# A change to a kernel

A Trainium2 kernel in raw Bass. Each change is traced through the code before it is run; then its result is given, and at the end why.

## The inputs

The reference program's inputs, by name, type and shape:

~~~text
x: float32 [32, 128, 128]
ctx_1024: float32 [32, 128, 128]
mask_1x1xSxS2_ik0: int32 [1, 1, 128, 128]
L0_attn_Wq: float32 [128, 128]
L0_attn_bq: float32 [128]
L0_attn_Wk: float32 [32, 128]
L0_attn_bk: float32 [32]
L0_attn_Wv: float32 [32, 128]
L0_attn_bv: float32 [32]
L0_attn_Wo: float32 [128, 128]
L0_attn_bo: float32 [128]
L0_xattn_w_q: float32 [128, 128]
L0_xattn_b_q: float32 [128]
L0_xattn_w_k: float32 [128, 128]
L0_xattn_b_k: float32 [128]
L0_xattn_w_v: float32 [128, 128]
L0_xattn_b_v: float32 [128]
L0_xattn_w_o: float32 [128, 128]
L0_xattn_b_o: float32 [128]
L0_ffn_sg_w: float32 [256, 128]
L0_ffn_su_w: float32 [256, 128]
L0_ffn_sd_w: float32 [128, 256]
L0_ffn_router_w: float32 [8, 128]
L0_ffn_routing_bias: float32 [8]
L0_ffn_wg: float32 [8, 256, 128]
L0_ffn_wu: float32 [8, 256, 128]
L0_ffn_wd: float32 [8, 128, 256]
L1_attn_Wq: float32 [1024, 128]
L1_attn_Wk: float32 [1024, 128]
L1_attn_Wv: float32 [1024, 128]
L1_attn_Wo: float32 [128, 1024]
L1_attn_rel_bias: float32 [32, 16]
L1_xattn_Wq: float32 [128, 128]
L1_xattn_bq: float32 [128]
L1_xattn_Wk: float32 [128, 128]
L1_xattn_bk: float32 [128]
L1_xattn_Wv: float32 [128, 128]
L1_xattn_bv: float32 [128]
L1_xattn_Wo: float32 [128, 128]
L1_xattn_bo: float32 [128]
L1_ffn_router_w: float32 [128, 8]
L1_ffn_w1: float32 [8, 128, 128]
L1_ffn_w2: float32 [8, 128, 128]
L1_ffn_shared_gate_up: float32 [128, 256]
L1_ffn_shared_down: float32 [128, 128]
L1_ffn_shared_gate_w: float32 [128, 1]
~~~

## The kernel

This version passes the check below. Parts that the changes do not touch are left out, as marked.

~~~python
from contextlib import ExitStack
from dataclasses import dataclass
from typing import Callable
import numpy as np
import concourse.bass as bass
from concourse import mybir
ALU = mybir.AluOpType
ACT = mybir.ActivationFunctionType
AX = mybir.AxisListType
F32 = mybir.dt.float32
F32R = mybir.dt.float32r
BF16 = mybir.dt.bfloat16
I32 = mybir.dt.int32
B, S, D = 32, 128, 128
H, HD = 16, 8
G = 2
NG = B // G
GT = G * S
RING = 4
# ... lines 20 to 23 left out
ROWS = sum(hi - lo for lo, hi in WINDOWS) * HD
HALVES = 2
HH = H // HALVES
BASE = 64
TILE, SLOT = 32, 16
SHIFT = 2
FA, SA, LA, MA, VA = 5, 4, 3, 3, 3
EPS = 1e-5
class At:
    STEPS = G * RING
    def __init__(self, reg, k):
        self.reg, self.k = reg, k
    def batch(self, mul, add=0):
        if self.reg is None:
            return self.k * mul + add
        return self.reg * (self.STEPS * mul) + (self.k * mul + add)
    def group(self, mul, add=0):
        if self.reg is None:
            return (self.k // G) * mul + add
        return self.reg * (self.STEPS // G * mul) + ((self.k // G) * mul + add)
    def turn(self, mul, add=0, ahead=0):
        k = (self.k + ahead) // self.STEPS + add
        return mul * k if self.reg is None else self.reg * mul + mul * k
    def pair(self, mul, ahead=0, add=0):
        k = (self.k // G + ahead) // 2 + add
        return mul * k if self.reg is None else self.reg * (self.STEPS // G // 2 * mul) + mul * k
    def has(self, lo, hi):
        return self.reg is not None or lo <= self.k <= hi
def need(engine, semaphore, value):
    if isinstance(value, int) and value <= 0:
        return
    engine.wait_ge(semaphore, value)
# ... lines 56 to 58 left out
class Semaphores:
# ... lines 60 to 75 left out
    def clear(self):
        with self.nc.Block() as block:
            @block.gpsimd
            def _(pool):
# ... lines 80 to 91 left out
def steps(engine, emit, first, loops, last):
    k = first
    for loop_from, loop_to in loops:
        for k in range(k, loop_from):
            emit(At(None, k))
        with engine.Fori(0, (loop_to - loop_from) // At.STEPS) as i:
            for k in range(loop_from, loop_from + At.STEPS):
                emit(At(i, k))
        k = loop_to
    for k in range(k, last + 1):
        emit(At(None, k))
def joined_steps(engine, lead, lead_emit, emit, first, loops, last, handed=None, ask=0):
# ... lines 104 to 123 left out
class Ahead:
    def __init__(self):
        self.lead = None
    def steps(self):
        return range(self.lead.first, self.lead.begun)
class Prepare:
    LATE = 2
    PIECES = 4
    def __init__(self, splits=(), folds=(), by_rel=None):
        self.splits, self.folds, self.by_rel = splits, folds, by_rel
    def cuts(self, n):
        at = [n * i // self.PIECES for i in range(self.PIECES + 1)]
# ... lines 136 to 150 left out
    def spread_bias(self, engine, by_rel_stored):
        source, by_rel_dram, _ = self.by_rel
        copies = KVH * S // D
        engine.dma_start(by_rel_dram.ap().rearrange("h (p i) r -> (h p) i r", i=copies), source[:].unsqueeze(1).to_broadcast([D, copies, RELS])).then_inc(by_rel_stored, 16)
    def load_bias(self, sp, by_rel_stored, bias_loaded):
        _, by_rel_dram, bias = self.by_rel
# ... lines 157 to 160 left out
    def take_hi(self, nc, act, i, early_loaded, late_loaded, hi_made):
# ... lines 162 to 165 left out
        whole, hi, _ = self.split_pieces()[i]
# ... lines 167 to 171 left out
    def fold(self, nc, pool, i, folds_loaded, fold_step):
        staging, _, halves, total, factor = self.folds[i]
# ... lines 174 to 182 left out
class Norm:
    SLOTS = 8
    def __init__(self, nc, ctx):
        def sb(label, shape):
            return ctx.enter_context(nc.sbuf_tensor(label, shape, F32))
        self.stats = sb("norm_stats", [S, self.SLOTS, 6])
        self.moments = sb("norm_moments", [S, self.SLOTS, 2])
        self.var_eps = sb("norm_var_eps", [S, self.SLOTS])
# ... lines 191 to 201 left out
    def finish(self, nc, pool, slot, batch, n, var_ready, count, finished, step=None, moments=None, var_eps=None):
        ring, these, plain = slice(slot, slot + n), bass.ds(batch, n), slice(0, n)
        moments, var_eps = moments or self.moments, var_eps or self.var_eps
        if step in (None, 0):
            nc.gpsimd.tensor_tensor(var_eps[:, ring], moments[:, ring, 1], self.eps[:, plain], ALU.add).then_inc(var_ready, 1)
        if step in (None, 1):
            nc.gpsimd.tensor_tensor(self.mean[:, these], moments[:, ring, 0], self.one[:, plain], ALU.mult)
        if step in (None, 2):
            pool.wait_ge(var_ready, count)
            nc.gpsimd.tensor_tensor(self.rstd[:, these], var_eps[:, ring], self.minus_half[:, plain], ALU.pow).then_inc(finished, 1)
# ... lines 212 to 218 left out
class Opening:
    PIECES = (0, 4, 8, 16, 24, 32)
    def __init__(self, nc, sem, ctx, a, x_sb, norm, ident, identb, by_rel):
        def sb(label, shape, dt=F32):
            return ctx.enter_context(nc.sbuf_tensor(f"load_{label}", shape, dt))
        self.a, self.x_sb, self.norm, self.ident, self.identb, self.by_rel = a, x_sb, norm, ident, identb, by_rel
# ... lines 225 to 229 left out
        self.stats, self.moments, self.var_eps = sb("stats", [S, B, 6]), sb("moments", [S, B, 2]), sb("var_eps", [S, B])
        self.ident_step, self.stats_taken, self.moments_ready = sem("ident_step"), sem("stats_taken"), sem("moments_ready")
        self.var_ready, self.rstd_ready = sem("var_ready"), sem("rstd_ready")
# ... lines 233 to 239 left out
    def load_x(self, sp, i):
        these = self.batches(i)
        part = slice(these.start, these.stop)
# ... lines 243 to 246 left out
    def place_ones(self, engine, QK):
        engine.wait_ge(self.ones_ready, 1)
        for p in range(RING):
            for half in range(HALVES):
                at = half * BASE + ROWS
                engine.dma_start(QK[p][at:at + SHIFT, 1], self.ones[:]).then_inc(self.ones_placed, 16)
    def make_ident(self, nc, pool):
        ident, ident_step = self.ident, self.ident_step
# ... lines 255 to 261 left out
    def finish(self, nc, pool, i):
        these = self.batches(i)
        pool.wait_ge(self.moments_ready, i + 1)
        self.norm.finish(nc, pool, these.start, these.start, len(these), self.var_ready, i + 1, self.rstd_ready, None, self.moments, self.var_eps)
# ... lines 266 to 287 left out
def head_attention(nc, sem, name, x_sb, norm, ident, identb, QK, layers, mask, scale, prepare, opening, make_lead, staging, make_follow, handed):
    with ExitStack() as ctx:
        tiles = ExitStack()
        def sb(label, shape, dt=F32):
            return tiles.enter_context(nc.sbuf_tensor(f"{name}_{label}", shape, dt))
        def psum(label, shape, dt=F32):
            return tiles.enter_context(nc.psum_tensor(f"{name}_{label}", shape, dt))
# ... lines 295 to 300 left out
        lead = None if make_lead is None else make_lead(tiles, ps_max, ps_exp, ps_pv, ps_out, ps_xv, ps_qk)
        NL = len(layers)
        NB_ALL, NG_ALL = NL * B, NL * NG
        kv_src = [source for _, source in layers]
        wq, wk, wv, wo = ([sb(f"w{c}{i}", [D, D]) for i in range(NL)] for c in "qkvo")
        bq, bk, bv = ([sb(f"b{c}{i}", [D, 1]) for i in range(NL)] for c in "qkv")
        bo = [sb(f"bo{i}", [S, D]) for i in range(NL)]
        xn = sb("xn", [S, G, D])
        xnT = [sb(f"xnT{p}", [D, GT]) for p in range(RING)]
# ... lines 310 to 338 left out
        moments_ready, var_ready, rstd_ready = sem("moments_ready"), sem("var_ready"), sem("rstd_ready")
# ... lines 340 to 343 left out
        xn_ready = sem("xn_ready")
# ... lines 345 to 347 left out
        qk_made = sem("qk_made")
        qk_ready = sem("qk_ready")
        v_made = sem("v_made")
        v_ready = sem("v_ready")
# ... lines 352 to 367 left out
        o_ready = sem("o_ready")
# ... lines 369 to 372 left out
        x_done = sem("x_done")
# ... lines 374 to 377 left out
        FIRST, LAST = -2 * FA - 1, NB_ALL + 2
        LOOPS = [(i * B + 4, i * B + (20 if NL > 1 else 12)) for i in range(NL)]
# ... lines 380 to 394 left out
        def slot(t, ahead=0):
# ... lines 396 to 417 left out
        def sp_program(sp):
# ... lines 419 to 435 left out
            def emit(t):
                if t.has(1 - MA, NB_ALL - MA):
# ... lines 438 to 441 left out
                    for half in range(HALVES):
                        at = half * BASE + ROWS
# ... lines 444 to 652 left out
        def act_program(act):
# ... lines 654 to 662 left out
            def emit(t):
                now, nxt, prev = t.has(0, NB_ALL - 1), t.has(1 - MA, NB_ALL - MA), t.has(1, NB_ALL)
                front = t.k % 2 == 0 and t.has(-2 * FA, 2 * NG_ALL - 2 - 2 * FA)
# ... lines 666 to 733 left out
        def pe_program(pe):
# ... lines 735 to 739 left out
            def take_banks(t):
                if t.k == FIRST:
                    pe.wait_ge(lead.qk_ready, 2 * NG)
                if t.k == -MA:
                    pe.wait_ge(lead.biased, B)
                if t.k == 0:
                    pe.wait_ge(lead.pT_ready, B)
                    pe.wait_ge(lead.v_ready, NG)
                if t.k == 1:
                    pe.wait_ge(lead.o_ready, B)
                    pe.wait_ge(lead.x_done, B)
# ... lines 751 to 783 left out
            def values(t, u):
                p, j = (t.k - 1) // G % RING, (t.k - 1) % G
                half, heads = heads_of(u ^ 1)
                if u == 0:
                    pe.wait_ge(v_ready, t.group(1, 0) if t.k % 2 == 0 else t.group(1, 1))
                    need(pe, o_ready, t.batch(1, -1))
                pe.wait_ge(exp_done, t.batch(UNITS, -UNITS + u + 1))
                for i, h in enumerate(heads):
                    at = half * HH + h
# ... lines 793 to 796 left out
            def transpose_x(t):
                pe.wait_ge(xn_ready, t.group(1, FA + 1))
# ... lines 799 to 802 left out
            def project_qk(t):
# ... lines 804 to 807 left out
                if kv_src[of] is not None:
                    pe.wait_ge(kv_loaded[p], t.turn(16, 1 - of * NG // RING, 2 * FA))
# ... lines 810 to 813 left out
                nc.tensor.matmul(ps_qk[:, 1, :], wk[of][:], kv_of(t, FA)[p][:], start=True, stop=True).then_inc(qk_made, 1)
# ... lines 815 to 834 left out
            def turn_o(t):
                pe.wait_ge(o_ready, t.batch(1, 0))
                need(pe, x_done, t.batch(1, -1))
                nc.tensor.transpose(ps_out[:, 0, :], o_tok[:].rearrange("s h d -> s (h d)"), ident[:]).then_inc(oT_made, 1)
# ... lines 839 to 842 left out
            def emit(t):
                even = t.k % 2 == 0
                now, nxt, prev = t.has(0, NB_ALL - 1), t.has(1 - MA, NB_ALL - MA), t.has(1, NB_ALL)
                front = even and t.has(-2 * FA, 2 * NG_ALL - 2 - 2 * FA)
# ... lines 847 to 871 left out
                if opening is not None and t.reg is None and t.k == FIRST + 6:
                    opening.multiply_table(nc, pe, ps_pv[:, 0:RELS])
                if t.reg is None:
                    if t.k == NB_ALL - 3:
                        pe.wait_ge(max_taken, UNITS * NB_ALL)
                        pe.wait_ge(v_ready, NG_ALL)
                    for j in FRONTS.get(t.k, ()):
                        follow.pe_front(pe, Turn(None, j))
            joined_steps(pe, lead, lead and lead.pe, emit, FIRST, LOOPS, LAST, handed)
# ... lines 881 to 885 left out
RELS = 2 * S
BUCKETS = 32
@dataclass
class Lead:
    pool: Callable
# ... lines 891 to 896 stand in the diff
    join: int
    begun: int
    rstd_ready: object
    qk_ready: object
    biased: object
    pT_ready: object
    v_ready: object
# ... lines 904 to 916 stand in the diff
    E = sb("E", [S, KVH, S])
    sums = sb("sums", [S, KVH])
    recip = sb("recip", [S, KVH])
    probs = sb("probs", [S, KVH, S])
    probsT = sb("probsT", [S, KVH, S])
# ... lines 922 to 927 left out
    ps_k, ps_q = bank_k, bank_q
    moments_ready, var_ready, rstd_ready, turns_pool = sem("moments_ready"), sem("var_ready"), sem("rstd_ready"), sem("turns_pool")
    xn_ready, xT_made, xT_ready = sem("xn_ready"), sem("xT_made"), sem("xT_ready")
    qk_made, qk_ready, v_made, v_ready = sem("qk_made"), sem("qk_ready"), sem("v_made"), sem("v_ready")
    scored, biased, max_ready, exp_done = sem("scored"), sem("biased"), sem("max_ready"), sem("exp_done")
    recip_ready, probs_ready = sem("recip_ready"), sem("probs_ready")
# ... lines 934 to 941 stand in the diff
        pool = nc.gpsimd
        if t.reg is None and t.k == FIRST:
            pool.sem_inc(rstd_ready, norm.SLOTS // G)
        if t.k % 2 == 1 and t.has(3, B + 1):
            pool.wait_ge(moments_ready, t.group(1, 0))
            apart(pool, t, turns_pool)
            norm.finish(nc, pool, (t.k - 3) % norm.SLOTS, t.group(G, -G), G, var_ready, t.group(1, 0), rstd_ready)
    dve = nc.vector
    def normalise(t):
        need(dve, xT_made, t.group(1, FG + 1))
        for j in range(G):
            last = norm.normalise(nc, xn[:, j, :], x_sb, t.group(G, (FG + 1) * G + j))
        last.then_inc(xn_ready, 1)
    def dve_step(t):
# ... lines 956 to 962 left out
        if t.has(-AHEAD, B - 1 - AHEAD):
            p = (t.k + AHEAD) % 2
            dve.wait_ge(scored, t.batch(1, AHEAD + 1))
            need(dve, exp_done, t.batch(1, AHEAD - 1))
            nc.vector.tensor_tensor(scores[p][:], ps_scores[:, :, 0:2 * S].rearrange("q r (j k) -> q r j k", j=2), bias[:], ALU.add).then_inc(biased, 1)
            dve.wait_ge(biased, t.batch(1, AHEAD + 1))
            nc.vector.tensor_reduce(neg_max[p][:], scores[p][:].rearrange("q r j k -> q (r j) k"), AX.X, ALU.max, negate=True).then_inc(max_ready, 1)
        if t.has(0, B - 1):
            dve.wait_ge(pv_done, t.batch(1, 1))
            need(dve, y_made, t.batch(1, 0))
            nc.vector.tensor_copy(oT[:], ps_o[:, 0:2, :]).then_inc(o_ready, 1)
        if not even and t.has(-2 * FG - 1, 2 * NG - 2 * FG - 3):
            normalise(t)
        if t.has(0, B - 1):
            dve.wait_ge(y_made, t.batch(1, 1))
            xb = row(x_sb, t.batch(1, 0))
            nc.vector.tensor_tensor(xb, ps_xy[:, GT:GT + D], xb, ALU.add).then_inc(x_done, 1)
        if t.has(1, B):
            dve.wait_ge(x_done, t.batch(1, 0))
            apart(dve, t, turns_dve)
            norm.take_stats(nc, x_sb, (t.k - 1) % norm.SLOTS, t.batch(1, -1)).then_inc(stats_taken, 1)
        if even and t.has(2, B):
            dve.wait_ge(stats_taken, t.batch(1, 0))
            apart(dve, t, turns_dve)
            dve.wait_ge(rstd_ready, t.group(1, 0))
# ... lines 988 to 990 left out
            last.then_inc(moments_ready, 1)
    act = nc.scalar
    def act_step(t):
        now = t.has(0, B - 1)
        front = t.k % 2 == 0 and t.has(-2 * FG, 2 * NG - 2 - 2 * FG)
        if now:
            act.wait_ge(pT_made, t.batch(1, 1))
            need(act, pv_done, t.batch(1, 0))
            nc.scalar.copy(probsT[:], ps_pT[:]).then_inc(pT_ready, 1)
        if front:
            act.wait_ge(xT_made, t.group(1, FG + 1))
            need(act, qk_made, t.group(2, 0))
            need(act, v_made, t.group(1, 0))
            nc.scalar.copy(xnT[par(t, 2 * FG)][:], ps_xy[:, 0:GT]).then_inc(xT_ready, 1)
# ... lines 1005 to 1010 left out
        if front:
            for i, (dst, src) in enumerate(((Q, ps_q), (K, ps_k))):
                act.wait_ge(qk_made, t.group(2, 2 * FG + i + 1))
                if i == 0:
                    need(act, scored, t.batch(1, 0))
                nc.scalar.copy(dst[par(t, 2 * FG)][:], src[:]).then_inc(qk_ready, 1)
        if t.k % 2 == 1 and t.has(-1, 2 * NG - 3):
            act.wait_ge(v_made, t.group(1, 2))
            need(act, pv_done, t.batch(1, -1))
            nc.scalar.copy(V[par(t, 1)][:], ps_v[:]).then_inc(v_ready, 1)
    pe = nc.tensor
    def pe_step(t):
        even = t.k % 2 == 0
        now = t.has(0, B - 1)
        front = even and t.has(-2 * FG, 2 * NG - 2 - 2 * FG)
# ... lines 1026 to 1031 left out
        if t.has(-AHEAD, B - 1 - AHEAD):
            p, b = par(t, AHEAD), (t.k + AHEAD) % G
            pe.wait_ge(qk_ready, t.group(2, 2 * ((t.k % G + AHEAD) // G) + 2))
# ... lines 1035 to 1041 left out
        if front:
            pe.wait_ge(xn_ready, t.group(1, FG + 1))
# ... lines 1044 to 1046 left out
            last.then_inc(xT_made, 1)
        if now:
            p, b = par(t), t.k % G
            pe.wait_ge(pT_ready, t.batch(1, 1))
            pe.wait_ge(v_ready, t.group(1, 1))
            need(pe, o_ready, t.batch(1, 0))
# ... lines 1053 to 1057 left out
        if front:
            pe.wait_ge(xT_ready, t.group(1, FG + 1))
            need(pe, qk_ready, t.group(2, 2 * FG))
            for weight, dst in ((wq, ps_q), (wk, ps_k)):
                for j in range(2):
                    last = nc.tensor.matmul(dst[:, j, :], weight[:, j * 128:(j + 1) * 128], xnT[par(t, 2 * FG)][:], start=True, stop=True)
                last.then_inc(qk_made, 1)
        if not even and t.has(-1, 2 * NG - 3):
            pe.wait_ge(xT_ready, t.group(1, 2))
            need(pe, v_ready, t.group(1, 1))
            for b in range(G):
                last = nc.tensor.matmul(ps_v[:, b, :], xnT[par(t, 1)][:, b * S:(b + 1) * S], wv[:], start=True, stop=True)
            last.then_inc(v_made, 1)
        if now:
            pe.wait_ge(o_ready, t.batch(1, 1))
            need(pe, x_done, t.batch(1, 0))
# ... lines 1074 to 1080 stand in the diff
EXP = 8
SLOTS = 16
CHUNKS = (
    [(None, True)] * 2 + [(e, True) for e in range(EXP) for _ in range(2)],
    [(e, False) for e in range(EXP)] + [(EXP, True)],
)
class Turn(At):
    STEPS = 2
# ... lines 1089 to 1100 left out
class Follow:
    sp_start: Callable
    sp_clear: Callable
    sp_tables: Callable
# ... lines 1105 to 1118 left out
def experts(nc, sem, name, x_sb, norm, ident, QK, w, small, matrices, layer, out, ctx, normed, over):
# ... lines 1120 to 1125 left out
    GATES = 2 if n_up == C else 3
    HB = 3 if n_up == C else 6
    LAG = HB // 3 + 2
    def sb(label, shape, dt=F32, stack=ctx):
        return stack.enter_context(nc.sbuf_tensor(f"{name}_{label}", shape, dt))
# ... lines 1131 to 1147 left out
    xn = [spare[0][:, p].rearrange("s (a d) -> s a d", a=MG) for p in range(2)]
    xnT = [spare[1][:, p] for p in range(2)]
# ... lines 1150 to 1154 left out
    xn_ready, xT_made, xnT_ready, xh_ready = sem("xn_ready"), sem("xT_made"), sem("xnT_ready"), sem("xh_ready")
# ... lines 1156 to 1158 left out
    def psum(label, shape):
        return ctx.enter_context(nc.psum_tensor(f"{name}_{label}", shape, F32))
# ... lines 1161 to 1170 left out
    ps_xT = ps_y
# ... lines 1172 to 1178 left out
    stats_taken, moments_ready = sem("stats_taken"), sem("moments_ready")
    var_ready, rstd_ready = sem("var_ready"), sem("rstd_ready")
# ... lines 1181 to 1183 left out
    AHEAD = GATES
    HEAD_ROWS = 2
    share_head, x_stored = sem("share_head"), sem("x_stored")
    FIRST, LAST, LOOP_FROM, LOOP_TO = -1, NMG + 1, 3, NMG - 1
    both = [c for c in range(C) if chunks[c][0] is not None and chunks[c][1]]
# ... lines 1189 to 1205 left out
    def wait_lo(engine, t, c, group=0):
# ... lines 1207 to 1242 left out
    def pool_front(pool, t):
        if t.k == -1:
            pool.sem_inc(xl_ready, 1)
        if t.has(0, NMG - 1):
            pool.wait_ge(xh_ready, t.batch(1, 2))
            tokens = bass.ds(t.batch(MT), MT)
            nc.gpsimd.tensor_tensor(xl[:, tokens], xnT[t.k % 2], xh[:, tokens].bitcast(F32), ALU.subtract).then_inc(xl_ready, 1)
    def pool_rest(pool):
        pool_front(pool, Turn(None, NMG - 1))
        over(pool)
        def emit(t):
            for c, (row, up) in enumerate(chunks):
                if not is_last and c in NORM_C and t.has(2, NMG + 1):
                    step = NORM_C.index(c)
                    if step == 0:
                        pool.wait_ge(moments_ready, t.batch(1, -1))
# ... lines 1259 to 1457 left out
    def act_rest(act):
# ... lines 1459 to 1476 left out
        def emit(t):
            now, prev = t.has(0, NMG - 1), t.has(1, NMG)
            for c in range(C):
# ... lines 1480 to 1485 left out
                if prev and c == EVAC_C + LAG - 1:
                    act.wait_ge(down_done, t.batch(C, 0))
                    need(act, y_turned, t.batch(1, 0))
                    nc.scalar.copy(yT[:], ps_y[:, (t.k - 1) % 2, :]).then_inc(y_copied, 1)
# ... lines 1490 to 1494 left out
    def pe_front(pe, t):
# ... lines 1496 to 1498 left out
        if t.has(0, NMG - 1):
            pe.wait_ge(xn_ready, t.batch(1, 1))
# ... lines 1501 to 1505 left out
            last.then_inc(xT_made, 1)
# ... lines 1507 to 1580 left out
W = S
HALF_B = B // 2
# ... lines 1583 to 1586 left out
def sparse_experts(nc, sem, name, x_sb, norm, ident, QK, w, small, matrices, ctx, normed, over, blank, ahead):
    def sb(label, shape, dt=F32, stack=ctx):
        return stack.enter_context(nc.sbuf_tensor(f"{name}_{label}", shape, dt))
    def psum(label, shape):
        return ctx.enter_context(nc.psum_tensor(f"{name}_{label}", shape, F32))
# ... lines 1592 to 1594 left out
    xnT = [sb(f"xnT{p}", [D, MT]) for p in range(2)]
# ... lines 1596 to 1603 left out
    before, ones = sb("before", [S, S], BF16), sb("ones", [S, S], BF16)
    above = tables[:, 0:COUNTS]
    earlier = tables[:, COUNTS:COUNTS + EXP * EXP].rearrange("s (e i) -> s e i", e=EXP)
    starts = tables[:, COUNTS + EXP * EXP:COUNTS + EXP * EXP + PER_HALF]
    spare = [q[:, 0].rearrange("r h t -> r (h t)").bitcast(F32).rearrange("r (p c) -> r p c", p=2) for q in QK]
    xn = [spare[g // 2][:, g % 2].rearrange("s (a d) -> s a d", a=MG) for g in range(NMG)]
# ... lines 1610 to 1624 left out
    xs = [sb(f"xs{p}", [S, D]) for p in range(RING)]
    rh = [sb(f"rh{p}", [D, W], F32R) for p in range(3)]
    rl = [sb(f"rl{p}", [D, W], F32R) for p in range(3)]
# ... lines 1628 to 1630 left out
    stats, moments, var_eps = sb("stats", [S, B, 6]), sb("moments", [S, B, 2]), sb("var_eps", [S, B])
# ... lines 1632 to 1634 left out
    ps_xT = psum("ps_xT", [D, 2, MT])
# ... lines 1636 to 1639 left out
    ps_logits = ps_y0[:].rearrange("s (b e) -> s b e", e=SLOTS)
    ps_where = [ps_xT[:, h, 0:(HALF_B + 1) * EXP].rearrange("s (b e) -> s b e", e=EXP) for h in range(2)]
    small_loaded, preset, blanked, cleared = sem("small_loaded"), sem("preset"), sem("blanked"), sem("cleared")
    xn_ready, xT_made, xnT_ready, xh_ready, xl_ready = sem("xn_ready"), sem("xT_made"), sem("xnT_ready"), sem("xh_ready"), sem("xl_ready")
# ... lines 1644 to 1647 left out
    rT_made, rh_ready, rl_ready = sem("rT_made"), sem("rh_ready"), sem("rl_ready")
    first_done, act_ready, hidden_ready, hT_made = sem("first_done"), sem("act_ready"), sem("hidden_ready"), sem("hT_made")
    hi_ready, lo_ready, last_done, half_added, y_out = sem("hi_ready"), sem("lo_ready"), sem("last_done"), sem("half_added"), sem("y_out")
    y_stored = [sem(f"y_stored{p}") for p in range(RING)]
    loaded = [sem.keep(f"gathered{p}") for p in range(GATHERS)]
    mixed, stats_taken, moments_ready, var_ready, rstd_ready = sem("mixed"), sem("stats_taken"), sem("moments_ready"), sem("var_ready"), sem("rstd_ready")
    SHARED = 32
    ROUTED = 2 * PER_HALF
    UNITS_ALL = B + ROUTED
    TURN_IN, LAG, TURN_H = 5, 3, 1
# ... lines 1658 to 1664 stand in the diff
        return u if u < SHARED else u - ROUTED
    def unit_of(b):
        return b if b < SHARED else b + ROUTED
    def exists(u):
# ... lines 1669 to 1674 stand in the diff
    def stored_of(u):
        return (u - SHARED) // RING + 1
    def half(h, n):
        return slice(h * n // 2, (h + 1) * n // 2)
    def sp_start(sp):
# ... lines 1680 to 1693 left out
    def sp_rest(sp):
        over(sp)
        for u in range(SHARED - 8, UNITS_ALL + 1):
            n = u + 8
            if exists(n) and routed(n):
                sp.wait_ge(scattered[half_of(n)], 16 * 2 * HALF_B)
                need(sp, rT_made, n - SHARED - RING + 1)
                sp.dma_start(xs[n % RING][:], rows_of(xs_dram, n)).then_inc(xs_loaded[n % RING], 16)
            n = u - 1
            if exists(n) and routed(n):
                sp.wait_ge(y_out, n + 1)
                sp.dma_start(rows_of(y_dram, n), y_sb[n % RING][:]).then_inc(y_stored[n % RING], 16)
    def pool_front(pool, t):
        if t.k == -1:
            pool.sem_inc(xl_ready, 1)
        if t.has(0, NMG - 1):
            pool.wait_ge(xh_ready, t.batch(1, 2))
# ... lines 1711 to 1716 stand in the diff
        for h in range(2):
            pool.wait_ge(placed, h + 1)
            pool.wait_ge(xn_ready, NMG // 2 * (h + 1))
            for b in range(h * HALF_B, (h + 1) * HALF_B):
                if b == 2:
                    pool_front(pool, Turn(None, NMG - 1))
                if b > h * HALF_B:
                    pool.wait_ge(scattered[h], 16 * 2 * (b - h * HALF_B))
                for choice in range(2):
                    pool.indirect_dma_start(xs_dram[h], bass.IndirectOffsetOnAxis(index[:, choice, b:b + 1], 0), xn[b // MG][:, b % MG, :], None).then_inc(scattered[h], 16)
        for h in range(2):
            for p in range(RING):
# ... lines 1729 to 1734 stand in the diff
                for choice in range(2):
# ... lines 1736 to 1747 stand in the diff
            for j in range(MG):
                last = norm.normalise(nc, xn[t.k + 1][:, j, :], x_sb, t.batch(MG, MG + j))
            last.then_inc(xn_ready, 1)
    step = 0
    def did(ins):
# ... lines 1753 to 1756 left out
    def per_token(v):
        return v.unsqueeze(2).to_broadcast([S, HALF_B, EXP])
    def route_logits(dve, h):
        these = half(h, B)
        dve.wait_ge(logits_made, 1 + (h + 1) * NMG // 2)
        nc.vector.tensor_tensor(logits[:, these], ps_logits[:, these, 0:EXP], router_bias[:, 0:EXP].unsqueeze(1).to_broadcast([S, HALF_B, EXP]),
                                ALU.add).then_inc(squashed, 1)
    def route_find(dve, h, choice):
# ... lines 1765 to 1770 left out
        did(nc.vector.tensor_tensor(hit[:, these], hit[:, these], rank[:].unsqueeze(1).to_broadcast([S, HALF_B, EXP]), ALU.mult))
# ... lines 1772 to 1779 left out
    def route_count(dve, h):
        these = half(h, B)
        nc.vector.tensor_tensor(many[:, h, 0:HALF_B, :], chosen[:, 0, these], chosen[:, 1, these], ALU.add).then_inc(marked, 1)
# ... lines 1783 to 1823 left out
    def dve_rest(dve):
# ... lines 1825 to 1829 left out
            nc.vector.tensor_tensor(hidden[u % 3][:], act_out[u % 3][:], ps_gu[:, u % 2, F:], ALU.mult).then_inc(hidden_ready, 1)
        def take_lo(u):
            dve.wait_ge(hi_ready, u + 1)
            need(dve, last_done, u - 2)
            nc.vector.tensor_tensor(hT_lo[u % 3][:], ps_hT[:, u % 2, 0:F], hT_hi[u % 3][:].bitcast(F32), ALU.subtract).then_inc(lo_ready, 1)
        def take_x_lo(u):
# ... lines 1836 to 1842 stand in the diff
            to = y_sb[u % RING][:] if routed(u) else row(x_sb, batch_of(u))
            if routed(u):
                need(dve, y_stored[u % RING], 16 * (stored_of(u) - 1))
                nc.vector.tensor_copy(to, high).then_inc(half_added, 1)
            else:
                nc.vector.tensor_tensor(to, high, to, ALU.add).then_inc(half_added, 1)
            dve.wait_ge(half_added, u + 1)
            nc.vector.tensor_tensor(to, low, to, ALU.add).then_inc(y_out, 1)
        def mix(b):
            dve.wait_ge(y_out, unit_of(b) + 1)
            for choice in range(2):
                n = 2 * b + choice
                dve.wait_ge(loaded[n % GATHERS], 16 * (n // GATHERS + 1))
                if choice == 1:
                    dve.wait_ge(mixed, n)
                nc.vector.scalar_tensor_tensor(row(x_sb, b), gathered[n % GATHERS][:], weight[:, choice, b:b + 1], row(x_sb, b), ALU.mult, ALU.add).then_inc(mixed, 1)
            dve.wait_ge(mixed, 2 * b + 2)
            nc.vector.bn_stats(stats[:, b, :], row(x_sb, b)).then_inc(stats_taken, 1)
            dve.wait_ge(stats_taken, b + 1)
            nc.vector.bn_aggr(moments[:, b, :], stats[:, b, :]).then_inc(moments_ready, 1)
        for u in range(FIRST, LAST + 1):
# ... lines 1864 to 1881 left out
            if u == SECOND["mark1"]:
                route_mark(dve, 1, 1)
                route_count(dve, 1)
            if u == SECOND["place"]:
                route_place(dve, 1)
            if u == SECOND["map"]:
# ... lines 1888 to 1903 stand in the diff
        if t.k == -1:
            act.sem_inc(xnT_ready, 1)
            act.sem_inc(xh_ready, 1)
        if t.has(0, NMG - 1):
            act.wait_ge(xT_made, t.batch(1, 1))
            need(act, logits_made, t.batch(1, 0))
            need(act, xl_ready, t.batch(1, 0))
            nc.scalar.copy(xnT[t.k % 2][:], ps_xT[:, t.k % 2, :]).then_inc(xnT_ready, 1)
            nc.scalar.copy(xh[:, bass.ds(t.batch(MT), MT)], ps_xT[:, t.k % 2, :]).then_inc(xh_ready, 1)
# ... lines 1913 to 1918 left out
    def act_rest(act):
# ... lines 1920 to 1924 left out
        def take_hi(u):
            act.wait_ge(hT_made, u + 1)
            need(act, last_done, u - 2)
            nc.scalar.copy(hT_hi[u % 3][:], ps_hT[:, u % 2, 0:F]).then_inc(hi_ready, 1)
        def take_x_hi(u):
# ... lines 1930 to 1936 stand in the diff
            if exists(u + TURN_H):
                take_hi(u + TURN_H)
            if exists(u + TURN_IN) and routed(u + TURN_IN):
                take_x_hi(u + TURN_IN)
            if u == FIRST:
# ... lines 1942 to 1949 stand in the diff
            pe.wait_ge(small_loaded, 48)
            pe.sem_inc(logits_made, 1)
        if t.has(0, NMG - 1):
            pe.wait_ge(xn_ready, t.batch(1, 1))
            need(pe, xh_ready, t.batch(1, 0))
            for j in range(MG):
                last = nc.tensor.transpose(ps_xT[:, t.k % 2, j * S:(j + 1) * S], xn[t.k][:, j, :], ident[:])
            last.then_inc(xT_made, 1)
        if t.has(1, NMG):
# ... lines 1959 to 1961 left out
            for j in range(MG):
                last = nc.tensor.matmul(ps_logits[:, bass.ds(t.batch(MG, j - MG), 1), :].rearrange("s a e -> s (a e)"),
                                        xnT[(t.k - 1) % 2][:, j * S:(j + 1) * S], router[:], start=True, stop=True)
            last.then_inc(logits_made, 1)
    def pe_rest(pe):
        over(pe)
        expert = {}
        def first_products(u):
            if routed(u):
                n = u - SHARED
# ... lines 1972 to 1975 left out
                pe.wait_ge(rl_ready, n + 1)
# ... lines 1977 to 1987 left out
        def turn_h(u):
            pe.wait_ge(hidden_ready, u + 1)
            need(pe, lo_ready, u - 1)
            for c in range(2):
                last = nc.tensor.transpose(ps_hT[:, u % 2, c * W:(c + 1) * W], hidden[u % 3][:, c * 128:(c + 1) * 128], ident[:])
            last.then_inc(hT_made, 1)
        def last_products(u):
            pe.wait_ge(lo_ready, u + 1)
            need(pe, y_out, u - 1)
# ... lines 1997 to 1999 left out
            for c in range(2):
                at = bass.ds(expert[u] * 2 + c, 1) if routed(u) else slice(c, c + 1)
                both = down[:, at].rearrange("f a p d -> f (a p d)")
                these = slice(c * W, (c + 1) * W)
                nc.tensor.matmul(out, hT_hi[u % 3][:, these], both, start=c == 0, stop=False, skip_group_check=True)
                last = nc.tensor.matmul(out, hT_lo[u % 3][:, these], both, start=False, stop=c == 1, skip_group_check=True)
            last.then_inc(last_done, 1)
# ... lines 2007 to 2017 stand in the diff
            rows = many[:, h].rearrange("s b e -> s (b e)")
            nc.tensor.matmul(ps_where[h].rearrange("s b e -> s (b e)"), before[:], rows, start=True, stop=False, skip_group_check=True)
            for b in range(HALF_B):
                last = nc.tensor.matmul(ps_where[h][:, b + 1:, :], ones[:], many[:, h, b, :].unsqueeze(1).to_broadcast([S, HALF_B - b, EXP]),
                                        start=False, stop=b == HALF_B - 1, skip_group_check=True)
            last.then_inc(counted, 1)
        for u in range(FIRST, LAST + 1):
# ... lines 2025 to 2031 left out
                turn_in(u + TURN_IN)
            if u == FIRST:
                count(0)
                pe_front(pe, Turn(None, NMG - 1))
            if u == FIRST + 1:
# ... lines 2037 to 2044 stand in the diff
def decoder(nc, a, out):
    scale = HD ** -0.5
    with ExitStack() as ctx:
        def sb(stack, label, shape, dt=F32):
            return stack.enter_context(nc.sbuf_tensor(label, shape, dt))
        x_sb = sb(ctx, "x_sb", [S, B, D])
        norm = Norm(nc, ctx)
        ident, identb = sb(ctx, "ident", [D, D]), sb(ctx, "identb", [D, D], BF16)
        bias = sb(ctx, "bias", [S, 2, 2, S])
        QK = [sb(ctx, f"QK{p}", [D, 2, HH, GT], BF16) for p in range(RING)]
        sems, first_sems, ahead = Semaphores(nc), Semaphores(nc), Ahead()
        finished, handed = nc.alloc_semaphore("finished"), nc.alloc_semaphore("handed")
        def heads(sem, name, layers, mask, prepare, opening, make_lead, staging, make_follow):
            names = ("q", "k", "v", "o", "bq", "bk", "bv", "bo")
            return head_attention(nc, sem, name, x_sb, norm, ident, identb, QK, [({c: a[f"{layer}_{c}"] for c in names}, kv) for layer, kv in layers],
                           mask, scale, prepare, opening, make_lead, staging, make_follow, None if make_lead is None else handed)
        def counts(layer):
            n = len(CHUNKS[layer])
            return {"gate": n, "up": sum(up for _, up in CHUNKS[layer]), "down": n}
        def matrices(stack, layer):
            if layer == 0:
                n = (EXP + 1) * 2
                return [*(sb(stack, f"experts0_gate_up_{part}", [128, 2 * n, 128], F32R) for part in ("hi", "lo")), sb(stack, "experts0_down", [128, n, 2, 128], F32R)]
# ... lines 2068 to 2082 left out
        def mixture(sem, layer, small, made):
            name = f"experts{layer}"
            def follow(stack, normed, over, blank):
                w = {c: a[f"{name}_{c}"] for c in ("router", "router_bias", "rank")}
                if layer == 0:
                    w["tables"] = a[f"{name}_tables"]
                    return sparse_experts(nc, sem, name, x_sb, norm, ident, QK, w, small, made, stack, normed, over, blank, ahead)
                return experts(nc, sem, name, x_sb, norm, ident, QK, w, small, made, layer, out, stack, normed, over)
            return follow
        with ExitStack() as shared:
            folded = [sb(shared, f"shared1_{c}", [D, FEAT]) for c in "qkvo"]
            with ExitStack() as first:
                made = matrices(first, 0)
                small = router_tiles(first, 0)
                with ExitStack() as staging:
                    by_rel = sb(staging, "by_rel", [D, RELS])
                    by_rel_dram = nc.dram_tensor("by_rel_dram", (KVH, S, RELS), F32)
# ... lines 2100 to 2103 left out
                    opening = Opening(nc, first_sems.stage("load"), staging, a, x_sb, norm, ident, identb, by_rel)
# ... lines 2105 to 2108 left out
            with ExitStack() as second:
                made = matrices(second, 1)
                small = router_tiles(second, 1)
                with ExitStack() as staging:
                    shared_sem = sems.stage("shared1")
                    def lead(stack, *banks):
                        ahead.lead = shared_heads(nc, shared_sem, "shared1", x_sb, norm, ident, folded, bias, stack, *banks)
                        first_sems.release()
                        return ahead.lead
                    late = heads(sems.stage("cross1"), "cross1", (("cross1", a["ctxT"]),), (a["mask"], a["maskT"]), Prepare(splits(staging, 1, made)), None,
                          lead, staging, mixture(sems.stage("experts1"), 1, small, made))
        with nc.Block() as block:
            @block.sync
            def _(sp):
# ... lines 2123 to 2127 left out
            def _(pool):
# ... lines 2129 to 2135 left out
            def _(dve):
# ... lines 2137 to 2140 left out
            def _(act):
# ... lines 2142 to 2145 left out
            def _(pe):
# ... lines 2147 to 2166 left out
def layout(i):
# ... lines 2168 to 2180 left out
    def padded(*columns):
        m = np.zeros((columns[0].shape[0], SLOTS), np.float32)
        at = 0
# ... lines 2184 to 2225 left out
~~~

## The check

Each version is built for the chip and then run in the instruction-level simulator with its race detector on. The run must end, and the outputs must be finite and agree with the reference within bounds. A version can fail by a data race, a semaphore race, a deadlock, NaN or inf, wrong values, a read of memory that it has not written, or a refusal by the build. The simulator fills memory that was never written with NaN and refuses most reads of bytes that still belong to an earlier tile.

## Change 1, to the kernel above

~~~diff
--- before.py
+++ after.py
@@ -891,6 +891,8 @@
     dve: Callable
     act: Callable
     pe: Callable
+    act_early: Callable
+    pe_early: Callable
     first: int
     loops: list
     last: int
@@ -904,13 +906,13 @@
     o_ready: object
     x_done: object
 def shared_heads(nc, sem, name, x_sb, norm, ident, folded, bias, ctx, bank_scores, bank_pT_v, bank_o, bank_xy, bank_k, bank_q):
-    def sb(label, shape, dt=F32):
-        return ctx.enter_context(nc.sbuf_tensor(f"{name}_{label}", shape, dt))
+    def sb(label, shape, dt=F32, side="left"):
+        return ctx.enter_context(nc.sbuf_tensor(f"{name}_{label}", shape, dt, side=side))
     wq, wk, wv, wo = folded
-    xn = sb("xn", [S, G, D])
-    xnT = [sb(f"xnT{p}", [D, GT]) for p in range(RING)]
-    Q = [sb(f"Q{p}", [128, 2, GT]) for p in range(RING)]
-    K = [sb(f"K{p}", [128, 2, GT]) for p in range(RING)]
+    xn = sb("xn", [S, G, D], side="right")
+    xnT = [sb(f"xnT{p}", [D, GT], side="right") for p in range(RING)]
+    Q = [sb(f"Q{p}", [128, 2, GT], side="right") for p in range(RING)]
+    K = [sb(f"K{p}", [128, 2, GT], side="right") for p in range(RING)]
     V = [sb(f"V{p}", [S, G, FEAT]) for p in range(RING)]
     scores = [sb(f"scores{p}", [S, 2, 2, S]) for p in range(2)]
     neg_max = [sb(f"neg_max{p}", [S, KVH]) for p in range(2)]
@@ -934,8 +936,8 @@
     pT_made, pT_ready = sem("pT_made"), sem("pT_ready")
     pv_done, o_ready, y_made, x_done = sem("pv_done"), sem("o_ready"), sem("y_made"), sem("x_done")
     stats_taken, turns_dve = sem("stats_taken"), sem("turns_dve")
-    FG, AHEAD = 3, 3
-    FIRST, LAST, LOOPS = -2 * FG - 1, B + 1, [(8, 16)]
+    FG, AHEAD, BEGUN = 3, 3, 14
+    FIRST, LAST, LOOPS = -2 * FG - 1, B + 1, [(BEGUN, BEGUN + At.STEPS)]
     def par(t, off=0):
         return ((t.k + off) // G) % RING
     def pool_step(t):
@@ -1074,7 +1076,29 @@
             for j in range(2):
                 last = nc.tensor.matmul(ps_xy[:, GT:GT + D], oT[:, j, :], wo[:, j * D:(j + 1) * D], start=j == 0, stop=j == 1)
             last.then_inc(y_made, 1)
-    return Lead(pool_step, dve_step, act_step, pe_step, FIRST, LOOPS, LAST, 2 * NG - 2 * FG - 1, 8, rstd_ready, qk_ready, biased, pT_ready, v_ready, o_ready, x_done)
+    def act_early(front, part):
+        if part == 0:
+            act.wait_ge(xT_made, front + 1)
+            nc.scalar.copy(xnT[front][:], ps_k[:, 0, :]).then_inc(xT_ready, 1)
+        else:
+            act.wait_ge(qk_made, 2 * front + part)
+            nc.scalar.copy((Q, K)[part - 1][front][:], ps_k[:]).then_inc(qk_ready, 1)
+    def pe_early(front, part):
+        if part == 0:
+            pe.wait_ge(xn_ready, front + 1)
+            need(pe, qk_ready, 2 * front)
+            for b in range(G):
+                last = nc.tensor.transpose(ps_k[:, 0, b * S:(b + 1) * S], xn[:, b, :], ident[:])
+            last.then_inc(xT_made, 1)
+        else:
+            if part == 1:
+                pe.wait_ge(xT_ready, front + 1)
+            else:
+                pe.wait_ge(qk_ready, 2 * front + 1)
+            for j in range(2):
+                last = nc.tensor.matmul(ps_k[:, j, :], (wq, wk)[part - 1][:, j * 128:(j + 1) * 128], xnT[front][:], start=True, stop=True)
+            last.then_inc(qk_made, 1)
+    return Lead(pool_step, dve_step, act_step, pe_step, act_early, pe_early, FIRST, LOOPS, LAST, 2 * NG - 2 * FG - 1, BEGUN, rstd_ready, qk_ready, biased, pT_ready, v_ready, o_ready, x_done)
 MG = 4
 NMG = B // MG
 MT = MG * S
@@ -1658,7 +1682,8 @@
     FIRST, LAST = -LAG, UNITS_ALL
     SECOND = {"logits": 0, "squash": 1, "find0": 3, "mark0": 4, "find1": 5, "mark1": 6, "count": 7, "place": 8, "map": 10}
     MIX_FROM, MIX_EACH = SHARED + PER_HALF + 6, 2
-    MIX_LAST = LAST + 1
+    LEAD_UNIT, LEAD_ALONE, LEAD_MIX = UNITS_ALL - 15, -3, -2
+    LEAD_FRONT, ONE_TURN = (LEAD_UNIT, LEAD_UNIT + 6), LEAD_UNIT
     def routed(u):
         return SHARED <= u < SHARED + ROUTED
     def batch_of(u):
@@ -1669,6 +1694,9 @@
         return 0 <= u < UNITS_ALL
     def half_of(u):
         return (u - SHARED) // PER_HALF
+    def xT_of(u):
+        n = u - SHARED
+        return ps_xT[:, 0 if u >= ONE_TURN else n % 2, 0:W]
     def rows_of(dram, u):
         j = (u - SHARED) % PER_HALF
         return dram[half_of(u)][j * W:(j + 1) * W]
@@ -1711,6 +1739,9 @@
             tokens = bass.ds(t.batch(MT), MT)
             nc.gpsimd.tensor_tensor(xl[:, tokens], xnT[t.k % 2][:], xh[:, tokens].bitcast(F32), ALU.subtract).then_inc(xl_ready, 1)
     def pool_rest(pool):
+        def finish(i):
+            pool.wait_ge(moments_ready, norm.SLOTS * (i + 1))
+            norm.finish(nc, pool, norm.SLOTS * i, norm.SLOTS * i, norm.SLOTS, var_ready, i + 1, rstd_ready, None, moments, var_eps)
         over(pool)
         ahead.lead.pool(At(None, ahead.steps()[0]))
         pool.wait_ge(cleared, 32 * CLEARS)
@@ -1729,6 +1760,8 @@
                 last = max(u for u in range(SHARED, SHARED + (h + 1) * PER_HALF) if u % RING == p)
                 pool.wait_ge(y_stored[p], 16 * stored_of(last))
             for b in range(h * HALF_B, (h + 1) * HALF_B):
+                if b == h * HALF_B + 12:
+                    finish(2 * h)
                 for n in range(2 * b - 2, 2 * b):
                     if n >= 0:
                         pool.wait_ge(loaded[n % GATHERS], 16 * (n // GATHERS + 1))
@@ -1736,12 +1769,12 @@
                     n = 2 * b + choice
                     need(pool, mixed, n - GATHERS + 1)
                     pool.indirect_dma_start(gathered[n % GATHERS][:], None, y_dram[h], bass.IndirectOffsetOnAxis(index[:, choice, b:b + 1], 0)).then_inc(loaded[n % GATHERS], 16)
-            for i in range(2 * h, 2 * h + 2):
-                pool.wait_ge(moments_ready, norm.SLOTS * (i + 1))
-                norm.finish(nc, pool, norm.SLOTS * i, norm.SLOTS * i, norm.SLOTS, var_ready, i + 1, rstd_ready, None, moments, var_eps)
-        pool.wait_ge(rstd_ready, 4)
+            if h == 0:
+                finish(1)
         for k in ahead.steps()[1:]:
             ahead.lead.pool(At(None, k))
+        finish(3)
+        pool.wait_ge(rstd_ready, 4)
     def dve_front(dve, t):
         if t.has(-1, NMG - 2):
             normed(dve, t.k + 1)
@@ -1836,7 +1869,7 @@
             n = u - SHARED
             dve.wait_ge(rh_ready, n + 1)
             need(dve, first_done, u - 2)
-            nc.vector.tensor_tensor(rl[n % 3][:], ps_xT[:, n % 2, 0:W], rh[n % 3][:].bitcast(F32), ALU.subtract).then_inc(rl_ready, 1)
+            nc.vector.tensor_tensor(rl[n % 3][:], xT_of(u), rh[n % 3][:].bitcast(F32), ALU.subtract).then_inc(rl_ready, 1)
         def take_out(u):
             dve.wait_ge(last_done, u + 1)
             high, low = ps_y[u % 2][:, 0:D], ps_y[u % 2][:, D:2 * D]
@@ -1888,16 +1921,18 @@
                 route_map(dve, 1)
             if (u - MIX_FROM) % MIX_EACH == 0 and 0 <= u - MIX_FROM < MIX_EACH * HALF_B:
                 mix((u - MIX_FROM) // MIX_EACH)
-            if 0 <= u - MIX_LAST <= LAST - MIX_LAST:
-                mix(HALF_B + u - MIX_LAST)
+            if u == LEAD_FRONT[0]:
+                dve.wait_ge(rstd_ready, 1)
+                ahead.lead.dve(At(None, -7))
+            if u == LEAD_FRONT[1]:
+                ahead.lead.dve(At(None, -5))
         dve.wait_ge(rstd_ready, 2)
-        left = list(range(HALF_B + LAST - MIX_LAST + 1, B))
-        for k in ahead.steps():
+        for k in range(LEAD_ALONE, ahead.steps().stop):
+            if k == 9:
+                dve.wait_ge(rstd_ready, 3)
             ahead.lead.dve(At(None, k))
-            if left:
-                mix(left.pop(0))
-        for b in left:
-            mix(b)
+            if 0 <= k - LEAD_MIX < HALF_B:
+                mix(HALF_B + k - LEAD_MIX)
         dve.wait_ge(moments_ready, B)
         dve.wait_ge(rstd_ready, 4)
     def act_front(act, t):
@@ -1930,7 +1965,7 @@
             n = u - SHARED
             act.wait_ge(rT_made, n + 1)
             need(act, first_done, u - 2)
-            nc.scalar.copy(rh[n % 3][:], ps_xT[:, n % 2, 0:W]).then_inc(rh_ready, 1)
+            nc.scalar.copy(rh[n % 3][:], xT_of(u)).then_inc(rh_ready, 1)
         for u in range(FIRST, LAST + 1):
             if exists(u + LAG):
                 squash(u + LAG)
@@ -1942,8 +1977,11 @@
                 act_front(act, Turn(None, NMG - 1))
             if u == SECOND["squash"]:
                 route_squash(act, 1)
+            for front, at in enumerate(LEAD_FRONT):
+                if u - at in (2, 4, 6):
+                    ahead.lead.act_early(front, (u - at) // 2 - 1)
         act.wait_ge(hi_ready, UNITS_ALL)
-        for k in ahead.steps():
+        for k in range(LEAD_ALONE, ahead.steps().stop):
             ahead.lead.act(At(None, k))
     def pe_front(pe, t):
         if t.k == -1:
@@ -2007,11 +2045,11 @@
         def turn_in(u):
             n = u - SHARED
             pe.wait_ge(xs_loaded[n % RING], 16 * (n // RING + 1))
-            need(pe, rl_ready, n - 1)
+            need(pe, rl_ready, n if u >= ONE_TURN else n - 1)
             if n < 2:
                 pe.wait_ge(placed, 2)
                 pe.wait_ge(xh_ready, NMG + 1)
-            nc.tensor.transpose(ps_xT[:, n % 2, 0:W], xs[n % RING][:], ident[:]).then_inc(rT_made, 1)
+            nc.tensor.transpose(xT_of(u), xs[n % RING][:], ident[:]).then_inc(rT_made, 1)
         def count(h):
             pe.wait_ge(marked, h + 1)
             pe.wait_ge(xh_ready, NMG + h)
@@ -2037,8 +2075,11 @@
                 pe_front(pe, Turn(None, NMG))
             if u == SECOND["count"]:
                 count(1)
+            for front, at in enumerate(LEAD_FRONT):
+                if u - at in (1, 3, 5):
+                    ahead.lead.pe_early(front, (u - at) // 2)
         pe.wait_ge(last_done, UNITS_ALL)
-        for k in ahead.steps():
+        for k in range(LEAD_ALONE, ahead.steps().stop):
             ahead.lead.pe(At(None, k))
     return Follow(sp_start, sp_clear, sp_tables, sp_rest, pool_blank, pool_front, pool_rest, dve_front, dve_logits, dve_choose, dve_combine, dve_rest,
                   act_front, act_route, act_rest, pe_front, pe_rest)
~~~

### Trace

1. Diff in order.
   - Lead gains `act_early` and `pe_early`.
   - In `shared_heads`, xn, xnT, Q and K move to `side="right"`; V, scores and the rest stay left.
   - BEGUN goes from 8 to 14, and LOOPS becomes (14, 22).
   - The early functions use bank ps_k and semaphores xn_ready, xT_made, xT_ready, qk_made and qk_ready.
   - sparse_experts gains LEAD_UNIT = UNITS_ALL-15, LEAD_FRONT, ONE_TURN and `xT_of`, which puts late turns in ps_xT slot 0.
   - Pool: `finish(0..3)` are placed at b=12, after half 0, at b=28, and after the lead steps.
   - DVE: lead steps -7 and -5 run inside the unit loop; the rest run from -3 with mix(16..31) interleaved, plus a wait at k=9.
   - ACT and PE: early calls in the unit loop, then lead steps from -3.
   - `turn_in` gets a stricter rl_ready wait.

2. Are lead steps lost? On PE and ACT the printed work for k<-3 is the front at k=-6 and -4. `par(t, 2*FG)` is (0//2)%4=0 at -6 and 1 at -4, matching `xnT[front]` and `(Q, K)[part - 1][front]`. On DVE, `normalise` acts at -7 and -5, both called; scores start at -3. Pool still runs all of -7..13. Counts after two fronts are xT_made 2, xT_ready 2, qk_made 4, qk_ready 4. At k=-2 the PE asks `need(pe, qk_ready, t.group(2, 2 * FG))` = -2+6 = 4, xn_ready = -1+4 = 3. The counts agree.

3. Early chain by hand, front 0 (u relative to LEAD_UNIT). DVE at 0: xT_made need is -4+4=0, batches 0 and 1, xn_ready 1. PE at +1 waits for xn_ready 1 and transposes into ps_k. ACT at +2 waits for xT_made 1 and copies. PE at +3 waits for xT_ready 1 and writes Q products to ps_k; ACT +4 copies at qk_made 1; PE +5 waits for qk_ready 1 and writes K; ACT +6 waits for qk_made 2. Front 1 begins at +6: DVE waits for xT_made 1 before overwriting xn; PE +7 waits for qk_ready 2. The last ACT call is at +12, and LAST is +15. Each wait points to an earlier unit or earlier in the same one, so no cycle follows; reads and writes of ps_k strictly alternate.

4. Which bank is ps_k? It is cross1's `ps_xv`, allocated in a hidden line, while sparse_experts has its own banks. ps_xT is [D, 2, 512] fp32, two banks. From ONE_TURN only slot 0 is used, freeing slot 1's bank. Is slot 1 drained before PE +1? Units before ONE_TURN are read by `take_x_hi` and `take_x_lo`; `turn_in(u)` with `rl_ready, n` waits for the preceding unit's rl, which itself waited for rh. turn_in(LEAD_UNIT) precedes PE +1, so slot 1 is drained. That ps_k coincides with this bank or a free one is not printed; collision would be a race, but no printed line shows it.

5. Does single-slot turning stall? turn_in(u+5) in PE loop u needs rl of u+4. That unit was transposed in PE loop u-1; ACT takes it in its loop u-1 (`take_x_hi(u + TURN_IN)`). DVE's call position is left out; at the same offset it needs only PE work of loop u-1. No cycle in printed lines. Writer and both readers all use `xT_of(u)` with the same threshold.

6. Does `finish(0)` arrive? DVE at LEAD_UNIT waits for rstd_ready 1. LEAD_UNIT - MIX_FROM = PER_HALF - 21. PER_HALF is hidden; two choices of 16 batches over 8 padded experts suggest 39 or 40, giving 18 or 19, so mix(0..9) are issued: moments 10 ≥ 8, mixed 20. Pool reaches b=12 after gather n=23, which needs mixed ≥ 24-GATHERS. GATHERS is not printed; four or more suffices.

7. Later norms. `finish(1)` needs moments 16; mix(15) is at MIX_FROM+30 = 68+PER_HALF, before LAST = 32+2*PER_HALF. DVE then waits for rstd_ready 2. Normalise at odd k takes batches 2*(k//2+4): k=7 gives 14 and 15, k=9 gives 16 and 17, k=13 gives 20 and 21. The wait for 3 at k=9 covers 16..23; mix(23) at k=5 has supplied moments 24. k=17 takes 24 and 25, after `rstd_ready, 4`. Every normalised row is covered.

8. Can the lead's own rstd_ready block mixing? Pool seeds it with 4 at k=-7. DVE at k=10 waits for 10//2 = 5, which needs pool step k=3, which follows all gathers. The last gather n=63 needs mixed ≥ 64-GATHERS; DVE has issued mix(27) by k=9, mixed 56. So GATHERS ≥ 8 is required. With eight, `finish(0)` at b=12 also sits exactly where gather n=23 needed mixed 16, that is mix(7); `finish(2)` at b=28 matches mix(23) likewise. The placement fits eight exactly, though the value is hidden. With eight, k=12 needs 6, from pool k=5, free of gathers.

9. `finish(3)` comes after pool k=13, which waits for moments_ready 6 from DVE k=12; mix(31) at DVE k=13 follows without needing `finish(3)`. DVE's wait for 4 comes after. var_ready counts 1..4 keep their order. Removed early `rstd_ready, 4` on Pool returns at the end. No block.

10. Memory. Left tiles after K slide down about 21 KiB (xn 1, xnT 4, Q 8, K 8 KiB). Their range lies within the former lead footprint, whose fronts, scores and values were written at k≤7 beside the old mixes. The right tiles need room above live sparse tiles; the total cannot be formed. wq and wk are `folded`, held in `shared`, folded before. The lead's semaphores come from `sems`, built before `first_sems.release()`, so they do not alias the live stage.

11. Loop (14, 22): one trip of 8; fronts valid to 24, scores to 28, odd normalise to 23. `has` is true throughout, and join is 25. Ring indices depend on k mod 8, so they stay right.

12. Legality: transposes are fp32, [128,128] each into ps_k, 2 KiB in one bank; ACT reads PSUM; Pool touches only SBUF. VectorE has one PSUM input in `rl`. The Trainium skill's PSUM page says accumulation groups open at once in one bank and quadrant lose data when a second start intervenes; here each product is a complete single matmul, so clearing bits harms nothing.

13. Weighing: no fault follows from printed lines. The riskiest access is the early write to ps_k beside running units, closed by `need(pe, rl_ready, n if u >= ONE_TURN else n - 1)` if the bank is slot 1's. A hidden bank overlap (race) comes next, then a GATHERS below 8 (deadlock). The forecast is a pass.

Verdict before the run: it passes the check (chance of passing: 72 in 100).

### Result

The version failed with a data race.

~~~text
PsumBankConflict: PSUM bank conflict (core 0): DVE READ(experts0_ps_y0) and the earlier PE WRITE(cross1_ps_max) both use PSUM bank 0, partitions 0-31, and nothing orders them: the earlier instruction is PE instruction #4765 and engine DVE is only synchronized with PE instructions through #4763.
Prior Instruction I-23661 :  PE Matmult out=[dt.float32@cross1_ps_max_set+128:[[1024, 128], [1, 128]]] in=[dt.float32@shared1_K0_set+256:[[512, 64], [1, 128]], dt.float32@shared1_Q0_set+256:[[512, 64], [1, 128]]] start_tensor_calc=True stop_tensor_calc=True tile_size=(64, 128) tile_position=(0, 0) 
Current Instruction I-7845 : DVE TensorCopy wait:S[experts0_y_stored1]>=304 out=[dt.float32@experts0_y_sb1_set:[[128, 128], [1, 128]]] in=[dt.float32@experts0_ps_y0_set:[[512, 128], [1, 128]]]  update:S[experts0_half_added]++1
~~~

## Trying a fix

The current instruction is DVE's `tensor_copy` in `take_out`: 304 = 16 * 19 gives `stored_of(u)` 20, and `y_sb` slot 1 gives u = 109, likely the last unit. The earlier one, PE #4765, is a lead score matmul into `ps_max`. The ordering reaches only #4763.
Formerly PE's first scores at k = -3 followed fronts that needed `xn_ready` from DVE's steps -7 and -5, issued after its unit loop. The change moves those fronts inside the loop and starts PE at `LEAD_ALONE`, so Q and K are ready early; `last_done` proves only PE's own product.
PE must wait for DVE's last read. `y_out` counts once per unit, after both reads; waiting for `UNITS_ALL` before the lead loop covers every later lead bank. ACT's first lead read still follows PE.

~~~diff
--- before.py
+++ after.py
@@ -2080,4 +2080,5 @@
                     ahead.lead.pe_early(front, (u - at) // 2)
         pe.wait_ge(last_done, UNITS_ALL)
+        pe.wait_ge(y_out, UNITS_ALL)
         for k in range(LEAD_ALONE, ahead.steps().stop):
             ahead.lead.pe(At(None, k))
~~~

The new wait puts every lead matmul from k = -3 after both DVE reads of each unit's `ps_y`. `y_out` reaches `UNITS_ALL` inside DVE's unit loop, which needs only the early PE calls, so no cycle arises. The early fronts stay early. What remains is a fault that the stop hid: left tiles now lie lower and may meet bytes still read by a DMA or a mix, or a gather count may block. A pass is more likely. Chance of passing: 80 in 100.

The patched version passed the check.

The run confirms that the added wait removes the reported conflict and that no other fault stops the check; the patched version was not run on a chip. It cures the fault and gives up only the overlap of PE's lead steps with DVE's last `take_out`. The early fronts stay. "needs only the early PE calls" is false: DVE's unit loop also waits for PE's unit products, for Pool's `rstd_ready` and, in `mix`, for gathers counted in `loaded`. No printed line makes any of these wait for a PE lead step from k = -3 on, so the conclusion that no cycle arises stands. That the wait "covers every later lead bank" rests on left-out lines, since the bank allocations and the place of `take_out` in DVE's unit loop are not printed; the passing run supports it.

## Why change 1 failed

At k=-3 the lead's score block waits for `qk_ready` of (-3//2)·2 + 2·2 + 2 = 2, a count that front 0 alone supplies from inside the unit loop. Before the change that count implied that DVE had left its unit loop.

The rule is in the Trainium skill's PSUM page: two engines on one bank and quadrant need a semaphore between them. A chip would be harmed if the accesses overlap: `PSUM_COLLISION` and wrong reads (not run).

The trace in hindsight. Step 2 stopped at "The counts agree." It took satisfied counts as safety and applied "scores start at -3" to DVE alone. The PE's scores also start there, and no step asked who still reads the bank they write.

The printed code showed the lost order: the old loops ran `ahead.steps()` whole after the units, and the new ones start at `LEAD_ALONE`. The bank overlap itself was not printed, but cross1's banks are lent to the lead, so the question was due.

Step 4 raised a bank race, but for `ps_k`, and step 13 ranked that access as the riskiest. That ranking and the forecast of a pass in step 13 were false: the access that failed was the score write that starts at k=-3, which had lost its order behind DVE's last `take_out`. The patched version keeps the early `ps_k` writes and the GATHERS dependence of step 8, and its run reported no failure for either.

Two other recounted numbers hold: k=-2 needs `qk_ready` 4 in step 2, and step 8's bound of 8 follows.

To carry over. When a stage's first steps are moved into the previous stage's loop, find which handshake used to hold the next stage's first PSUM write behind the old readers. A wait on the writer's own completion count does not replace it.
